# A change to a kernel

A Trainium2 kernel in raw Bass. Each change is traced through the code before it is run; then its result is given, and at the end why.

## The inputs

The reference program's inputs, by name, type and shape:

~~~text
x: float32 [16, 512, 256]
adj: int32 [16, 512, 512]
L0_gnn_attn_w: float32 [3, 512]
L0_gnn_attn_b: float32 [3]
L0_gnn_W1: float32 [3, 256, 1024]
L0_gnn_b1: float32 [3, 1024]
L0_gnn_W2: float32 [3, 1024, 256]
L0_gnn_b2: float32 [3, 256]
L0_gnn_g1: float32 [3, 256]
L0_gnn_beta1: float32 [3, 256]
L0_gnn_g2: float32 [3, 256]
L0_gnn_beta2: float32 [3, 256]
L1_gnn_W: float32 [256, 256]
L1_gnn_a: float32 [512, 1]
~~~

## The kernel

This version passes the check below. Parts that the changes do not touch are left out, as marked.

~~~python
from contextlib import ExitStack
import concourse.bass as bass
from concourse import mybir
F32 = mybir.dt.float32
F32R = mybir.dt.float32r
BF16 = mybir.dt.bfloat16
I32 = mybir.dt.int32
ALU = mybir.AluOpType
ACT = mybir.ActivationFunctionType
P = 128
EPS = 1e-5
SLOPE = 0.2
MASKED = -1e30
class Counted:
    def __init__(self, sem, per, unit):
        self.sem, self.per, self.unit = sem, per, unit
    def at(self, step, k=None):
        return step * (self.per * self.unit) + (self.per if k is None else k) * self.unit
def begun(value):
    return not isinstance(value, int) or value > 0
def gnn_program(nc, x, adj, attn_w, attn_b, W1, b1, W2, b2, g1, beta1, g2, beta2, Wl, al, out):
    B, N, D = x.shape
    LAYERS, _, F = W1.shape
    NC = N // P
    KC = D // P
    FC = F // P
    STEPS = 2 * LAYERS
    PAIRS = B // 2
    RING = 3
    LAST = LAYERS - 1
    BY_VECTOR = (1, 3, 4)
    BY_POOL = tuple(f for f in range(FC) if f not in BY_VECTOR)
    def lo_turn(f):
        return (1, BY_VECTOR.index(f) + 1) if f in BY_VECTOR else (0, BY_POOL.index(f) + 1)
    with ExitStack() as ctx:
        def sb(name, shape, dt):
            return ctx.enter_context(nc.sbuf_tensor(name, shape, dt))
        def sem(name, per=1, unit=1):
            return Counted(ctx.enter_context(nc.semaphore(name)), per, unit)
# ... lines 40 to 44 left out
        VECS = LAYERS * (FC + 2 * KC)
# ... lines 46 to 93 left out
        o_tmp = sb("o_tmp", [P, 2, D], F32)
# ... lines 95 to 111 left out
        def bank(name):
            return ctx.enter_context(nc.psum_tensor(name, [P, 512], F32))
        ps_u = [bank("ps_u0"), bank("ps_u1")]
        ps_d = [bank("ps_d0"), bank("ps_d1")]
        ps_a = [bank("ps_a0"), bank("ps_a1")]
        ps_t = [bank("ps_t0"), bank("ps_t1")]
        loaded = sem("loaded", 1, 16)
        weights_in = [sem(f"weights_in{i}", 1, 16) for i in range(2)]
# ... lines 120 to 133 left out
        mask_pe = sem("mask_pe", NC + 1)
        mask_ready = sem("mask_ready", NC + 1)
        s_ready = sem("s_ready")
        sj_bc = sem("sj_bc")
# ... lines 138 to 145 left out
        rsum_ready = sem("rsum_ready", NC)
        y_ready = sem("y_ready", NC)
        ln1_chain = sem("ln1_chain", 4)
        ln1_rstd = sem("ln1_rstd")
# ... lines 150 to 184 left out
        o_done = sem("o_done", NC)
        o_low = sem("o_low", NC)
        o_leaky = sem("o_leaky", NC)
        o_ready = sem("o_ready", NC)
        stored = [sem(f"stored{side}", NC, 16) for side in range(2)]
        block = ctx.enter_context(nc.Block())
# ... lines 191 to 195 left out
        SETUP = 4 + 4 * (LAYERS - 1) + 2 * KC
        SMALL = 10
        def staged(i):
            _, _, _, k, n = weight_loads[i]
            return stage[min(i, 1)][:, 0:k * n].rearrange("p (k n) -> p k n", k=k)
        def each_pair(engine, body):
            body(0, True, PAIRS == 1)
            if PAIRS > 2:
                with engine.Fori(1, PAIRS - 1) as pair:
                    body(pair, False, False)
            if PAIRS > 1:
                body(PAIRS - 1, False, True)
        def slots(pair, first, last):
            for layer in range(LAYERS):
                for side in range(2):
                    n = pair * STEPS + 2 * layer + side
                    final = None
                    if side == 1 and layer == LAST:
                        final = pair * 2
                    if side == 0 and layer == 0 and not first:
                        final = pair * 2 - 1
                    prepare = pair * 2 + 2 + side if layer == LAST and not last else None
                    attend = not (side == 1 and layer == LAST and last)
                    yield n, side, layer, final, prepare, attend, (layer + side) % LAYERS
        @block.sync
        def _(sp):
# ... lines 222 to 226 left out
                (w_last[:, :, 0:D], Wl.rearrange("(k p) f -> p k f", p=P)),
                (a_row, al.rearrange("(t d) o -> o t d", t=2).broadcast_to([P, 2, D])),
                (g2_row[:, :, :], g2.rearrange("(o l) d -> o l d", o=1).broadcast_to([P, LAYERS, D])),
                (beta2_row[:, :, :], beta2.rearrange("(o l) d -> o l d", o=1).broadcast_to([P, LAYERS, D])),
                (b2_two, b2.rearrange("(o l) d -> o l d", o=1).broadcast_to([2, LAYERS, D])),
                (bias_col[:, 0, :], attn_b.rearrange("(o l) -> o l", o=1).broadcast_to([P, LAYERS])),
            ]
            assert len(small) == SMALL
            def load_weights(i):
                if i >= 2:
                    sp.wait_ge(w_low.sem, w_low.at(i - 1))
                sp.dma_start(staged(i), weight_loads[i][0]).then_inc(weights_in[i % 2].sem, 16)
            def load_input(g, side, step_before):
                if step_before is not None:
                    sp.wait_ge(y_ready.sem, y_ready.at(step_before))
                sp.dma_start(x_nat[:, side, :, 0:D], x[g].rearrange("(c p) d -> p c d", p=P)).then_inc(x_loaded[side].sem, 16)
                load_adjacency(g, range(NC))
            def load_adjacency(g, chunks):
                for c in chunks:
                    if begun(self_added.at(g, c - 1)):
                        sp.wait_ge(self_added.sem, self_added.at(g, c - 1))
                    sp.dma_start(adj_in[:, c % 2, :], adj[g][c * P:(c + 1) * P, :]).then_inc(adj_loaded[c % 2].sem, 16)
            def load_residual(pair, side):
                g = pair * 2 + side
                if begun(stored[side].at(pair - 1)):
                    sp.wait_ge(stored[side].sem, stored[side].at(pair - 1))
                sp.dma_start(x_res[:, side, :, :], x[g].rearrange("(c p) d -> p c d", p=P)).then_inc(res_loaded[side].sem, 16)
            def store(g, side):
                for c in range(NC):
                    sp.wait_ge(o_ready.sem, o_ready.at(g, c + 1))
                    sp.dma_start(out[g][c * P:(c + 1) * P, :], x_res[:, side, c, :]).then_inc(stored[side].sem, 16)
            load_adjacency(0, (0, 1))
            sp.wait_ge(consts.sem, consts.at(0))
            sp.dma_start(x_nat[:, 0, :, 0:D], x[0].rearrange("(c p) d -> p c d", p=P)).then_inc(x_loaded[0].sem, 16)
            for dst, src in small:
                sp.dma_start(dst, src).then_inc(loaded.sem, 16)
            load_adjacency(0, (2, 3))
            load_weights(0)
            load_weights(1)
            load_input(1, 1, None)
            def pair_body(pair, first, last):
                for n, side, layer, final, prepare, attend, _ in slots(pair, first, last):
                    if layer == 0 and not first:
                        store(pair * 2 - 2 + side, side)
                    if first and n + 2 < len(weight_loads):
                        load_weights(n + 2)
                    if layer == LAST:
                        if first and side == 0:
                            sp.wait_ge(w_low.sem, w_low.at(len(weight_loads) - 1))
                        load_residual(pair, side)
                    if prepare is not None:
                        load_input(prepare, side, n)
            each_pair(sp, pair_body)
            for side in range(2):
                store(B - 2 + side, side)
            for side in range(2):
                sp.wait_ge(stored[side].sem, stored[side].at(PAIRS - 1))
        @block.tensor
        def _(pe):
            def columns_to_rows(dst, col):
                for c in range(NC):
                    last = pe.transpose(dst[:, c * P:(c + 1) * P], col[:, c:c + 1].broadcast_to([P, P]),
                                        ident[:, :])
                return last
            def mask_transposes(g, side, chunks):
                for c in chunks:
                    view = ps_t[c % 2][:, :].bitcast(BF16)
                    if c >= 2:
                        pe.wait_ge(mask_ready.sem, mask_ready.at(g, c - 1))
                    if c < NC:
                        pe.wait_ge(nat_ready.sem, nat_ready.at(g, c + 1))
                    for j in range(NC):
                        block = mask_nat[:, side, c, j * P:(j + 1) * P] if c < NC else diag_nat[:, j, :]
                        last = pe.transpose(view[:, j * P:(j + 1) * P], block, ident_b[:, :])
                    last.then_inc(mask_pe.sem, 1)
            def scores_row(n):
                pe.wait_ge(s_ready.sem, s_ready.at(n))
                columns_to_rows(ps_t[0], s_j).then_inc(sj_bc.sem, 1)
            def bound_rows(n):
                pe.wait_ge(row_chain.sem, row_chain.at(n))
                columns_to_rows(ps_t[0], low).then_inc(rows_bc.sem, 1)
                columns_to_rows(ps_t[1], high).then_inc(rows_bc.sem, 1)
            def attend_out(n, side, layer, g, late):
                if layer == 0:
                    pe.wait_ge(x0_ready.sem, x0_ready.at(g))
                else:
                    pe.wait_ge(x_ready.sem, x_ready.at(n - 2))
                for c in range(NC):
                    if c >= 2:
                        pe.wait_ge(y_ready.sem, y_ready.at(n, c - 1))
                    elif late is not None:
                        pe.wait_ge(o_leaky.sem, o_leaky.at(late, NC - 1 + c))
                    elif begun(y_ready.at(n - 1)):
                        pe.wait_ge(y_ready.sem, y_ready.at(n - 1))
                    for j in range(NC):
                        if c == 0:
                            pe.wait_ge(p_ready.sem, p_ready.at(n, j + 1))
                        last = pe.matmul(ps_a[c % 2][:, 0:D + 1], probs[:, j, c * P:(c + 1) * P], x_nat[:, side, j, :],
                                         start=(j == 0), stop=(j == NC - 1))
                    last.then_inc(agg_done.sem, 1)
            def turn_tokens(source, applied, turned, step):
                for c in range(NC):
                    pe.wait_ge(applied.sem, applied.at(step, c + 1))
                    for k in range(KC):
                        last = pe.transpose(ps_t[k][:, c * P:(c + 1) * P], source[:, c, k * P:(k + 1) * P], ident[:, :])
                        if c == NC - 1:
                            last.then_inc(turned.sem, 1)
            def up_first(n, layer):
# ... lines 335 to 342 left out
                for f in range(2):
# ... lines 344 to 348 left out
                    last.then_inc(u_done.sem, 1)
            def up(n, layer, f):
                pe.wait_ge(gelu_done.sem, gelu_done.at(n, f - 1))
                lhs = slice(f * P, (f + 1) * P)
                terms = [(w, h, k) for k in range(KC) for w, h in ((w1_hi, h_hi), (w1_hi, h_lo), (w1_lo, h_hi))]
                for i, (w, h, k) in enumerate(terms):
                    last = pe.matmul(ps_u[f % 2][:, :], w[:, layer, k, lhs], h[:, k, :],
                                     start=(i == 0), stop=(i == len(terms) - 1))
                last.then_inc(u_done.sem, 1)
            def residual(n, layer):
                for c in range(NC):
# ... lines 360 to 368 left out
                    pe.matmul(dst[:, cols:cols + D], ones_r[:, :], b2_parts[:, layer, :], start=False, stop=False,
                              skip_group_check=True)
            def down(n, layer, f):
                if f == 0:
                    residual(n, layer)
                by, turn = lo_turn(f)
                pe.wait_ge(lo_done[by].sem, lo_done[by].at(n, turn))
                r = f % RING
                for c in range(NC):
                    cols = (c % 2) * D
                    tok = slice(c * P, (c + 1) * P)
                    for i, (h, w) in enumerate(((gelu_hi, w2_hi), (gelu_hi, w2_lo), (gelu_lo, w2_hi))):
                        last = pe.matmul(ps_d[c // 2][:, cols:cols + D], h[:, r, tok], w[:, layer, f, :],
                                         start=False, stop=(f == FC - 1 and i == 2), skip_group_check=True)
                    if f == FC - 1 and c % 2 == 1:
                        last.then_inc(d_done.sem, 1)
                    if f < FC - 1 and c == NC - 1:
                        last.then_inc(d_used.sem, 1)
            def project(g, n):
                pe.wait_ge(g_act.sem, g_act.at(g))
                for c in range(NC):
                    if c >= 2:
                        pe.wait_ge(wh_copy.sem, wh_copy.at(g, c - 1))
                    else:
                        pe.wait_ge(y_ready.sem, y_ready.at(n, NC - 1 + c))
                    for k in range(KC):
                        last = pe.matmul(ps_a[c % 2][:, 0:D + 2], h_last[:, k, c * P:(c + 1) * P], w_last[:, k, :],
                                         start=(k == 0), stop=(k == KC - 1))
                    last.then_inc(wh_done.sem, 1)
            def final_rows(g):
                pe.wait_ge(wh_copy.sem, wh_copy.at(g))
                columns_to_rows(ps_a[1], wh[:, :, D]).then_inc(g_rows.sem, 1)
            def final_out(g, chunks):
                pe.wait_ge(wh_scaled.sem, wh_scaled.at(g))
                for c in chunks:
                    if c >= 2:
                        pe.wait_ge(o_leaky.sem, o_leaky.at(g, c - 1))
                    for j in range(NC):
                        last = pe.matmul(ps_a[c % 2][:, 0:D], probs[:, j, c * P:(c + 1) * P], wh[:, j, 0:D],
                                         start=(j == 0), stop=(j == NC - 1))
                    last.then_inc(o_done.sem, 1)
            pe.wait_ge(consts.sem, consts.at(2))
            mask_transposes(0, 0, range(NC + 1))
            pe.wait_ge(mask_ready.sem, mask_ready.at(0, NC + 1))
            scores_row(0)
            bound_rows(0)
            pe.wait_ge(loaded.sem, loaded.at(SMALL - 1))
            pe.transpose(ps_u[0][:, 0:VECS], vec_rows, ident[0:VECS, 0:VECS]).then_inc(vec_tr.sem, 1)
            attend_out(0, 0, 0, 0, None)
            mask_transposes(1, 1, range(NC + 1))
            pe.wait_ge(mask_ready.sem, mask_ready.at(1, NC + 1))
            turn_tokens(normed, ln1_apply, h_tr, 0)
            pe.wait_ge(setup_v.sem, setup_v.at(SETUP - 1))
            def regular_slot(n, side, layer, late, prepare, graph_a, layer_a):
                up_first(n, layer)
                up(n, layer, 2)
                up(n, layer, 3)
                down(n, layer, 0)
                pe.wait_ge(h_act.sem, h_act.at(n))
                if late is None:
                    scores_row(n + 1)
                down(n, layer, 1)
                up(n, layer, 4)
                if late is not None:
                    scores_row(n + 1)
                    final_out(late, range(NC))
                down(n, layer, 2)
                bound_rows(n + 1)
                up(n, layer, 5)
                down(n, layer, 3)
                up(n, layer, 6)
                attend_out(n + 1, 1 - side, layer_a, graph_a, late)
                pe.wait_ge(q_ready.sem, q_ready.at(n + 1))
                if prepare is not None:
                    mask_transposes(prepare, 0, (0, 1))
                down(n, layer, 4)
                if prepare is not None:
                    mask_transposes(prepare, 0, (2, 3))
                up(n, layer, 7)
                if prepare is not None:
                    mask_transposes(prepare, 0, (4,))
                down(n, layer, 5)
                if prepare is not None:
                    pe.wait_ge(mask_ready.sem, mask_ready.at(prepare, NC + 1))
                turn_tokens(normed, ln1_apply, h_tr, n + 1)
                down(n, layer, 6)
                down(n, layer, 7)
            def final_slot(n, side, layer, final, late, attend, graph_a, layer_a):
                up_first(n, layer)
                pe.wait_ge(h_act.sem, h_act.at(n))
                up(n, layer, 2)
                up(n, layer, 3)
                if late is not None:
                    mask_transposes(graph_a, 1, (0, 1))
                down(n, layer, 0)
                down(n, layer, 1)
                if late is not None:
                    mask_transposes(graph_a, 1, (2, 3))
                up(n, layer, 4)
                if late is not None:
                    final_out(late, (0, 1))
                    mask_transposes(graph_a, 1, (4,))
                down(n, layer, 2)
                if late is not None:
                    final_out(late, (2, 3))
                    pe.wait_ge(mask_ready.sem, mask_ready.at(graph_a, NC + 1))
                    scores_row(n + 1)
                if attend and late is None:
                    scores_row(n + 1)
                up(n, layer, 5)
                down(n, layer, 3)
                if attend:
                    bound_rows(n + 1)
                up(n, layer, 6)
                down(n, layer, 4)
                up(n, layer, 7)
                if attend:
                    attend_out(n + 1, 1 - side, layer_a, graph_a, late)
                turn_tokens(wh, lng_apply, g_tr, final)
                down(n, layer, 5)
                project(final, n + 1 if attend else n)
                final_rows(final)
                if attend:
                    turn_tokens(normed, ln1_apply, h_tr, n + 1)
                down(n, layer, 6)
                down(n, layer, 7)
            def pair_body(pair, first, last):
                for n, side, layer, final, prepare, attend, layer_a in slots(pair, first, last):
                    graph_a = pair * 2 + 1 if side == 0 else pair * 2 + 2
                    late = pair * 2 - 2 + side if layer == 0 and not first else None
                    if first and side == 0:
                        pe.wait_ge(w_high.sem, w_high.at(2 * layer + 1))
                        pe.wait_ge(w_low.sem, w_low.at(2 * layer + 1))
                    if final is None:
                        regular_slot(n, side, layer, late, prepare if side == 0 else None, graph_a, layer_a)
                    else:
                        final_slot(n, side, layer, final, late, attend, graph_a, layer_a)
            each_pair(pe, pair_body)
            final_out(B - 2, range(NC))
            turn_tokens(wh, lng_apply, g_tr, B - 1)
            pe.wait_ge(o_leaky.sem, o_leaky.at(B - 2))
            project(B - 1, B * LAYERS - 1)
            final_rows(B - 1)
            final_out(B - 1, range(NC))
        @block.scalar
        def _(act):
            def mask_copies(g, side, chunks):
                if begun(mask_g_ready.at(g - 2)):
                    act.wait_ge(mask_g_ready.sem, mask_g_ready.at(g - 2))
                for c in chunks:
                    act.wait_ge(mask_pe.sem, mask_pe.at(g, c + 1))
                    src = ps_t[c % 2][:, :].bitcast(BF16)[:, 0:N].rearrange("p (j i) -> p j i", i=P)
                    dst = mask_t[:, side, :, c * P:(c + 1) * P] if c < NC else diag_t[:, side, :, :]
                    act.activation(dst, src, ACT.Copy).then_inc(mask_ready.sem, 1)
            def input_apply(g, side):
                act.wait_ge(ln0_shift.sem, ln0_shift.at(g))
                for c in range(NC):
                    last = act.activation(x_nat[:, side, c, 0:D], x_nat[:, side, c, 0:D], ACT.Relu,
                                          bias=x0_shift[:, c:c + 1], scale=rstd[:, c:c + 1])
                last.then_inc(x0_ready.sem, 1)
            def low_row(n):
                act.wait_ge(rows_bc.sem, rows_bc.at(n, 1))
                act.activation(low_sb[:, :], ps_t[0][:, :], ACT.Copy).then_inc(low_ready.sem, 1)
            def exps(n):
                for j in range(NC):
                    act.wait_ge(q_masked[j % 2].sem, q_masked[j % 2].at(n, j // 2 + 1))
                    act.activation(probs[:, j, :], probs[:, j, :], ACT.Exp, bias=s_j2[:, j:j + 1]).then_inc(p_ready.sem, 1)
            def h_split(n, layer):
                for k in range(KC):
                    act.wait_ge(h_tr.sem, h_tr.at(n, k + 1))
                    act.activation(h_hi[:, k, :], ps_t[k][:, :], ACT.Identity,
                                   bias=beta1_col[:, layer, k:k + 1], scale=g1_col[:, layer, k:k + 1]).then_inc(hi_ready.sem, 1)
                    act.activation(h_full[:, k, :], ps_t[k][:, :], ACT.Identity, bias=beta1_col[:, layer, k:k + 1],
                                   scale=g1_col[:, layer, k:k + 1]).then_inc(h_act.sem, 1)
            def gelu(n, layer, f):
                act.wait_ge(u_done.sem, u_done.at(n, f + 1))
                by, turn = lo_turn((f - 2) % FC)
                step = n if f >= 2 else n - 1
                if begun(lo_done[by].at(step, turn)):
                    act.wait_ge(lo_done[by].sem, lo_done[by].at(step, turn))
                full = act.activation(g_full[:, f % 2, :], ps_u[f % 2][:, :], ACT.Gelu, bias=b1_col[:, layer, f:f + 1])
                if f == 0:
                    full.then_inc(gelu_done.sem, 1)
                    return
                if f >= RING:
                    act.wait_ge(d_used.sem, d_used.at(n, f - RING + 1))
                act.activation(gelu_hi[:, f % RING, :], ps_u[f % 2][:, :], ACT.Gelu,
                               bias=b1_col[:, layer, f:f + 1]).then_inc(gelu_done.sem, 1)
            def final_h(g):
                for k in range(KC):
                    act.wait_ge(g_tr.sem, g_tr.at(g, k + 1))
                    act.activation(h_last[:, k, :], ps_t[k][:, :], ACT.Relu).then_inc(g_act.sem, 1)
            def final_wh(g):
                for c in range(NC):
                    act.wait_ge(wh_done.sem, wh_done.at(g, c + 1))
                    act.activation(wh[:, c, :], ps_a[c % 2][:, 0:D + 2], ACT.Copy).then_inc(wh_copy.sem, 1)
            def final_low(g):
                act.wait_ge(g_rows.sem, g_rows.at(g))
                act.activation(low_sb[:, :], ps_a[1][:, :], ACT.Copy, scale=SLOPE).then_inc(g_low.sem, 1)
            def final_exps(g):
                for j in range(NC):
                    act.wait_ge(g_neg.sem, g_neg.at(g, j + 1))
                    act.activation(probs[:, j, :], probs[:, j, :], ACT.Exp, bias=col_neg[:, j:j + 1],
                                   accum_out=col_sum[:, j:j + 1]).then_inc(g_exp.sem, 1)
            def high_part(i):
                act.wait_ge(weights_in[i % 2].sem, weights_in[i % 2].at(i // 2))
                act.activation(weight_loads[i][1], staged(i), ACT.Copy).then_inc(w_high.sem, 1)
            mask_copies(0, 0, range(NC + 1))
            input_apply(0, 0)
            high_part(0)
# ... lines 579 to 582 left out
            exps(0)
            mask_copies(1, 1, range(NC + 1))
            act.wait_ge(vec_ready.sem, vec_ready.at(0))
            h_split(0, 0)
            def pair_body(pair, first, last):
                for n, side, layer, final, prepare, attend, layer_a in slots(pair, first, last):
                    late = pair * 2 - 2 + side if layer == 0 and not first else None
                    masks_y = pair * 2 + 1 if side == 0 and late is not None else None
                    masks_x = prepare if side == 0 else None
                    gelu(n, layer, 0)
                    gelu(n, layer, 1)
                    gelu(n, layer, 2)
                    if late is not None:
                        final_exps(late)
                    if masks_y is not None:
                        mask_copies(masks_y, 1, (0, 1))
                    if masks_y is not None:
                        mask_copies(masks_y, 1, (2, 3))
                    if attend and layer_a == 0:
                        input_apply(pair * 2 + 1 + side, 1 - side)
                    gelu(n, layer, 3)
                    if first and n + 2 < len(weight_loads):
                        high_part(n + 2)
                    gelu(n, layer, 4)
                    if masks_y is not None:
                        mask_copies(masks_y, 1, (4,))
                    if final is not None:
                        gelu(n, layer, 5)
                    if attend:
                        low_row(n + 1)
                        exps(n + 1)
                    if final is None:
                        gelu(n, layer, 5)
                    gelu(n, layer, 6)
                    if final is not None:
                        final_h(final)
                    if masks_x is not None:
                        mask_copies(masks_x, 0, (0, 1))
                    if masks_x is not None:
                        mask_copies(masks_x, 0, (2, 3))
                    gelu(n, layer, 7)
                    if final is not None:
                        final_wh(final)
                        final_low(final)
                    if masks_x is not None:
                        mask_copies(masks_x, 0, (4,))
                    if attend:
                        h_split(n + 1, layer_a)
            each_pair(act, pair_body)
            final_exps(B - 2)
            final_h(B - 1)
            final_wh(B - 1)
            final_low(B - 1)
            final_exps(B - 1)
        @block.vector
        def _(dve):
            def norm_stats(source, chain, idx):
                for c in range(NC):
                    last = dve.bn_stats(stats[:, c, :], source(c))
                last.then_inc(chain.sem, 1)
                variance(chain, idx)
            def variance(chain, idx):
                dve.wait_ge(chain.sem, chain.at(idx, 1))
                dve.tensor_tensor(mean_sum[:, :], stats[:, :, 1], stats[:, :, 4], ALU.add)
                dve.tensor_tensor(mean_gap[:, :], stats[:, :, 1], stats[:, :, 4], ALU.subtract)
                dve.scalar_tensor_tensor(out=squares[:, :], in0=stats[:, :, 2], scalar=D * EPS,
                                         in1=stats[:, :, 5], op0=ALU.add, op1=ALU.add).then_inc(chain.sem, 1)
                dve.wait_ge(chain.sem, chain.at(idx, 2))
                dve.tensor_scalar(mean[:, :], mean_sum[:, :], 0.5, None, ALU.mult)
                dve.scalar_tensor_tensor(out=gap_sq[:, :], in0=mean_gap[:, :], scalar=0.25,
                                         in1=mean_gap[:, :], op0=ALU.mult, op1=ALU.mult).then_inc(chain.sem, 1)
                dve.wait_ge(chain.sem, chain.at(idx, 3))
                dve.scalar_tensor_tensor(out=var_eps[:, :], in0=squares[:, :], scalar=1.0 / D,
                                         in1=gap_sq[:, :], op0=ALU.mult, op1=ALU.add).then_inc(chain.sem, 1)
            def prepare_masks(g, side, chunks):
                for c in chunks:
                    blk = slice(c * P, (c + 1) * P)
                    dve.wait_ge(adj_loaded[c % 2].sem, adj_loaded[c % 2].at(g, c // 2 + 1))
                    dve.tensor_scalar(mask_nat[:, side, c, :], adj_in[:, c % 2, :], 0.0, MASKED, ALU.is_le, ALU.mult)
                    dve.tensor_scalar(diag_nat[:, c, :], adj_in[:, c % 2, blk], 0.0, MASKED, ALU.is_le, ALU.mult)
                    dve.tensor_tensor(adj_self[:, :], adj_in[:, c % 2, blk], ident[:, :], ALU.add).then_inc(self_added.sem, 1)
                    dve.wait_ge(self_added.sem, self_added.at(g, c + 1))
                    dve.tensor_scalar(mask_nat[:, side, c, blk], adj_self[:, :], 0.0, MASKED,
                                      ALU.is_le, ALU.mult).then_inc(nat_ready.sem, 1)
                    dve.wait_ge(nat_ready.sem, nat_ready.at(g, c + 1))
            def prepare_x(g, side, pair, meanwhile=None, late=None):
                dve.wait_ge(x_loaded[side].sem, x_loaded[side].at(pair))
                norm_stats(lambda c: x_nat[:, side, c, 0:D], ln0_chain, g)
                if meanwhile is not None:
                    gelu_rest(meanwhile, 1)
                if late is not None:
                    final_scale(late)
                dve.wait_ge(ln0_rstd.sem, ln0_rstd.at(g))
                dve.scalar_tensor_tensor(out=x0_shift[:, :], in0=mean[:, :], scalar=-1.0, in1=rstd[:, :],
                                         op0=ALU.mult, op1=ALU.mult).then_inc(ln0_shift.sem, 1)
            def token_dots(source, row_i, row_j, init_i, init_j, to_i, to_j):
                for c in range(NC):
                    dve.tensor_tensor_reduce(junk[:, 2 * c * D:(2 * c + 1) * D], source(c), row_i, 1.0, init_i,
                                             ALU.mult, ALU.add, to_i[:, c:c + 1])
                    last = dve.tensor_tensor_reduce(junk[:, (2 * c + 1) * D:(2 * c + 2) * D], source(c), row_j, 1.0,
                                                    init_j, ALU.mult, ALU.add, to_j[:, c:c + 1])
                return last
            def neighbour_max(n, side):
# ... lines 686 to 688 left out
                for c in range(NC):
                    last = dve.tensor_tensor_reduce(junk[:, c * N:(c + 1) * N], ps_t[0][:, :], mask_nat[:, side, c, :],
                                                    1.0, -3e38, ALU.add, ALU.max, s_max[:, c:c + 1])
                last.then_inc(max_ready.sem, 1)
# ... lines 693 to 701 left out
            def bounded_scores(n, side, graph_before=None):
# ... lines 703 to 708 left out
                def masked(j):
                    dve.wait_ge(q_ready.sem, q_ready.at(n, j + 1))
                    dve.tensor_tensor(probs[:, j, :], probs[:, j, :], mask_t[:, side, j, :],
                                      ALU.add).then_inc(q_masked[1].sem, 1)
                for j in range(NC):
                    dve.scalar_tensor_tensor(out=probs[:, j, :], in0=ps_t[1][:, :], scalar=s_j8[:, j:j + 1],
                                             in1=low_sb[:, :], op0=ALU.add, op1=ALU.max).then_inc(q_ready.sem, 1)
                    if j >= 2 and j % 2 == 0:
                        masked(j - 1)
                masked(NC - 1)
            def attention_sum(n, side, final=None, prepare=None):
                for c in range(NC):
                    dve.wait_ge(agg_done.sem, agg_done.at(n, c + 1))
                    dve.reciprocal(r_sum[:, c:c + 1], ps_a[c % 2][:, D:D + 1]).then_inc(rsum_ready.sem, 1)
                    dve.wait_ge(rsum_ready.sem, rsum_ready.at(n, c + 1))
                    dve.scalar_tensor_tensor(out=normed[:, c, :], in0=ps_a[c % 2][:, 0:D],
                                             scalar=r_sum[:, c:c + 1], in1=x_nat[:, side, c, 0:D],
                                             op0=ALU.mult, op1=ALU.add).then_inc(y_ready.sem, 1)
                    dve.wait_ge(y_ready.sem, y_ready.at(n, c + 1))
                    last = dve.bn_stats(stats[:, c, :], normed[:, c, :])
                    if c == NC - 1:
                        last.then_inc(ln1_chain.sem, 1)
                    if final is not None and 2 * c < NC:
                        final_apply(final, side, (2 * c, 2 * c + 1))
                    if prepare is not None:
                        prepare_masks(prepare, 1 - side, (c,))
                variance(ln1_chain, n)
            def attention_norm(n):
                dve.wait_ge(ln1_rstd.sem, ln1_rstd.at(n))
                for c in range(NC):
                    dve.tensor_scalar(normed[:, c, :], normed[:, c, :], mean[:, c:c + 1], rstd[:, c:c + 1],
                                      ALU.subtract, ALU.mult).then_inc(ln1_apply.sem, 1)
                dve.wait_ge(ln1_apply.sem, ln1_apply.at(n))
            def h_rest(n):
                for k in range(KC):
                    dve.wait_ge(h_act.sem, h_act.at(n, k + 1))
                    dve.tensor_tensor(h_lo[:, k, :], h_full[:, k, :],
                                      h_hi[:, k, :].bitcast(F32), ALU.subtract).then_inc(h_ready.sem, 1)
                dve.wait_ge(h_ready.sem, h_ready.at(n))
            def gelu_high(n):
                dve.wait_ge(gelu_done.sem, gelu_done.at(n, 1))
                dve.tensor_copy(gelu_hi[:, 0, :], g_full[:, 0, :]).then_inc(hi0_done.sem, 1)
            def gelu_rest(n, f):
                dve.wait_ge(gelu_done.sem, gelu_done.at(n, f + 1))
                dve.tensor_tensor(gelu_lo[:, f % RING, :], g_full[:, f % 2, :],
                                  gelu_hi[:, f % RING, :].bitcast(F32), ALU.subtract).then_inc(lo_done[1].sem, 1)
            def ff_norm(n, meanwhile=()):
                def source(c):
                    return ps_d[c // 2][:, (c % 2) * D:(c % 2 + 1) * D]
# ... lines 758 to 774 left out
            def layer_scores(n, layer, side, g):
                def source(c):
                    return x_nat[:, side, c, 0:D] if layer == 0 else normed[:, c, :]
                if layer == 0:
                    dve.wait_ge(x0_ready.sem, x0_ready.at(g))
                token_dots(source, attn_row[:, layer, 0, :], attn_row[:, layer, 1, :],
                           bias_col[:, 0, layer:layer + 1], 0.0 if layer == 0 else bias_col[:, 1, layer:layer + 1],
                           s_i, s_j).then_inc(s_ready.sem, 1)
                dve.wait_ge(s_ready.sem, s_ready.at(n))
            def final_norm(g, n, side):
                dve.wait_ge(x_ready.sem, x_ready.at(n))
                norm_stats(lambda c: x_res[:, side, c, :], lng_chain, g)
            def final_apply(g, side, chunks):
                dve.wait_ge(lng_rstd.sem, lng_rstd.at(g))
                for c in chunks:
                    dve.tensor_scalar(wh[:, c, 0:D], x_res[:, side, c, :], mean[:, c:c + 1], rstd[:, c:c + 1],
                                      ALU.subtract, ALU.mult).then_inc(lng_apply.sem, 1)
                if c == NC - 1:
                    dve.wait_ge(lng_apply.sem, lng_apply.at(g))
            def final_mask(g, side):
                dve.tensor_copy(mask_g[:, :, :], mask_t[:, side, :, :]).then_inc(mask_g_ready.sem, 1)
                dve.wait_ge(mask_g_ready.sem, mask_g_ready.at(g, 1))
                for c in range(NC):
                    last = dve.tensor_copy(mask_g[:, c, c * P:(c + 1) * P], diag_t[:, side, c, :])
                last.then_inc(mask_g_ready.sem, 1)
                dve.wait_ge(mask_g_ready.sem, mask_g_ready.at(g, 2))
            def final_bounded(g, first_chunk):
                def scores(j):
                    dve.scalar_tensor_tensor(out=probs[:, j, :], in0=ps_a[1][:, :], scalar=sg_j8[:, j:j + 1],
                                             in1=low_sb[:, :], op0=ALU.add, op1=ALU.max).then_inc(g_q.sem, 1)
                def greatest(j):
                    dve.tensor_tensor_reduce(probs[:, j, :], probs[:, j, :], mask_g[:, j, :], 1.0,
                                             -3e38, ALU.add, ALU.max, col_max[:, j:j + 1]).then_inc(g_max.sem, 1)
                def negate(j):
                    dve.wait_ge(g_max.sem, g_max.at(g, j + 1))
                    dve.tensor_scalar(col_neg[:, j:j + 1], col_max[:, j:j + 1], -1.0, None, ALU.mult).then_inc(g_neg.sem, 1)
                scores(first_chunk)
                dve.wait_ge(g_q.sem, g_q.at(g, first_chunk + 1))
                scores(first_chunk + 1)
                greatest(first_chunk)
                dve.wait_ge(g_q.sem, g_q.at(g, first_chunk + 2))
                negate(first_chunk)
                greatest(first_chunk + 1)
                negate(first_chunk + 1)
            def final_begin(g, n):
                dve.wait_ge(g_low.sem, g_low.at(g))
                dve.wait_ge(g_rows.sem, g_rows.at(g))
                dve.tensor_scalar(sg_j8[:, :], wh[:, :, D + 1], 1.0 - SLOPE, None, ALU.mult).then_inc(sg_scaled.sem, 1)
                dve.wait_ge(sg_scaled.sem, sg_scaled.at(g))
                dve.wait_ge(agg_done.sem, agg_done.at(n))
                final_bounded(g, 0)
            def final_scale(g):
                dve.wait_ge(g_exp.sem, g_exp.at(g))
                dve.reciprocal(col_r[:, :], col_sum[:, :]).then_inc(g_r.sem, 1)
                dve.wait_ge(g_r.sem, g_r.at(g))
                for c in range(NC):
                    last = dve.tensor_scalar(wh[:, c, 0:D], wh[:, c, 0:D], col_r[:, c:c + 1], None, ALU.mult)
                last.then_inc(wh_scaled.sem, 1)
            def final_leaky(g, chunks):
                for c in chunks:
                    dve.wait_ge(o_done.sem, o_done.at(g, c + 1))
                    if c >= 2:
                        dve.wait_ge(o_ready.sem, o_ready.at(g, c - 1))
                    dve.tensor_scalar(o_tmp[:, c % 2, :], ps_a[c % 2][:, 0:D], SLOPE, None, ALU.mult).then_inc(o_low.sem, 1)
                    dve.wait_ge(o_low.sem, o_low.at(g, c + 1))
                    dve.tensor_tensor(o_tmp[:, c % 2, :], ps_a[c % 2][:, 0:D], o_tmp[:, c % 2, :],
                                      ALU.max).then_inc(o_leaky.sem, 1)
            dve.wait_ge(consts.sem, consts.at(2))
# ... lines 843 to 848 left out
            def step(instruction):
                instruction.then_inc(setup_v.sem, 1)
                count[0] += 1
                dve.wait_ge(setup_v.sem, setup_v.at(count[0] - 1))
# ... lines 853 to 870 left out
            assert count[0] == SETUP
            attention_sum(0, 0, prepare=1)
            attention_norm(0)
            h_rest(0)
            def pair_body(pair, first, last):
                for n, side, layer, final, prepare, attend, layer_a in slots(pair, first, last):
                    other = 1 - side
                    graph_a = pair * 2 + 1 if side == 0 else pair * 2 + 2
# ... lines 879 to 887 left out
                    if attend and layer_a == 0:
                        prepare_x(graph_a, other, pair + side, n if late is None else None, late)
                    if prepare is not None and side == 1:
                        prepare_masks(prepare, side, (0, 1))
                    if attend:
                        layer_scores(n + 1, layer_a, other, graph_a)
# ... lines 894 to 897 left out
                    if late is not None and side == 1:
                        final_scale(late)
                    if late is not None and side == 0:
                        gelu_rest(n, 3)
                        final_leaky(late, range(NC))
                    if attend:
                        neighbour_max(n + 1, other)
                    if late is not None and side == 1:
                        final_leaky(late, range(NC))
                    if final is None:
                        gelu_rest(n, 3)
                    gelu_rest(n, 4)
                    if attend:
                        bounded_scores(n + 1, other, late)
                    if layer == LAST and side == 0:
                        final_mask(pair * 2, 0)
                    if final is not None:
                        final_norm(final, n - 1, other)
                    if attend:
                        attention_sum(n + 1, other, final, prepare if side == 0 else None)
                        attention_norm(n + 1)
                    else:
                        final_apply(final, other, range(NC))
                    if prepare is not None and side == 1:
                        prepare_masks(prepare, side, (2, 3))
                    if final is not None:
                        final_begin(final, n + 1 if attend else n)
                    if attend:
                        h_rest(n + 1)
            each_pair(dve, pair_body)
            ff_norm(B * LAYERS - 1)
            final_bounded(B - 2, 2)
            final_mask(B - 1, 1)
            final_scale(B - 2)
            final_leaky(B - 2, range(NC))
            final_norm(B - 1, B * LAYERS - 1, 1)
            final_apply(B - 1, 1, range(NC))
            final_begin(B - 1, B * LAYERS - 1)
            final_bounded(B - 1, 2)
            final_scale(B - 1)
            final_leaky(B - 1, range(NC))
        @block.gpsimd
        def _(pool):
            def inverse_root(chain, idx, done):
                pool.wait_ge(chain.sem, chain.at(idx))
                pool.tensor_tensor(rstd[:, :], var_eps[:, :], minus_half[:, :], ALU.pow).then_inc(done.sem, 1)
            def layer_input(n, side, layer, step=None):
                pool.wait_ge(ln2_apply.sem, ln2_apply.at(n))
                row = g2_row[:, layer:layer + 1, :].broadcast_to([P, NC, D])
                if layer < LAST:
                    target = x_nat[:, side, :, 0:D]
                    pool.tensor_tensor(target, normed[:, :, :], row, ALU.mult).then_inc(x_scaled.sem, 1)
                    pool.wait_ge(x_scaled.sem, x_scaled.at(n))
                    shift = beta2_row[:, layer:layer + 1, :].broadcast_to([P, NC, D])
                    pool.tensor_tensor(target, target, shift, ALU.add).then_inc(x_ready.sem, 1)
                else:
                    if step is not None:
                        gelu_rest(step, 2)
                    pool.tensor_tensor(normed[:, :, :], normed[:, :, :], row, ALU.mult).then_inc(x_scaled.sem, 1)
                    pool.wait_ge(x_scaled.sem, x_scaled.at(n))
                    pool.tensor_tensor(x_res[:, side, :, :], x_res[:, side, :, :], normed[:, :, :],
                                       ALU.add).then_inc(x_ready.sem, 1)
            def residual_shift(pair, side):
                g = pair * 2 + side
                pool.wait_ge(res_loaded[side].sem, res_loaded[side].at(pair))
                row = beta2_row[:, LAST:LAST + 1, :].broadcast_to([P, NC, D])
                pool.tensor_tensor(x_res[:, side, :, :], x_res[:, side, :, :], row, ALU.add).then_inc(res_beta.sem, 1)
                pool.wait_ge(res_beta.sem, res_beta.at(g))
            def gelu_rest(n, f):
                if f == 0:
                    pool.wait_ge(hi0_done.sem, hi0_done.at(n))
                else:
                    pool.wait_ge(gelu_done.sem, gelu_done.at(n, f + 1))
                pool.tensor_tensor(gelu_lo[:, f % RING, :], g_full[:, f % 2, :],
                                   gelu_hi[:, f % RING, :].bitcast(F32), ALU.subtract).then_inc(lo_done[0].sem, 1)
            def mask_scores(n, side):
                for j in range(0, NC, 2):
                    pool.wait_ge(q_ready.sem, q_ready.at(n, j + 1))
                    pool.tensor_tensor(probs[:, j, :], probs[:, j, :], mask_t[:, side, j, :],
                                       ALU.add).then_inc(q_masked[0].sem, 1)
            def final_add(g, side):
                for c in range(NC):
                    pool.wait_ge(o_leaky.sem, o_leaky.at(g, c + 1))
                    pool.tensor_tensor(x_res[:, side, c, :], x_res[:, side, c, :], o_tmp[:, c % 2, :],
                                       ALU.add).then_inc(o_ready.sem, 1)
            pool.memset(ident[:, :], 0.0)
            pool.memset(ones_f, 1.0)
# ... lines 985 to 994 left out
            def low_part(i):
                pool.wait_ge(w_high.sem, w_high.at(i))
                pool.tensor_tensor(weight_loads[i][2], staged(i), weight_loads[i][1].bitcast(F32),
                                   ALU.subtract).then_inc(w_low.sem, 1)
# ... lines 999 to 1003 left out
            def pair_body(pair, first, last):
                for n, side, layer, final, prepare, attend, layer_a in slots(pair, first, last):
                    other = 1 - side
                    graph_a = pair * 2 + 1 if side == 0 else pair * 2 + 2
                    late = pair * 2 - 2 + side if layer == 0 and not first else None
                    begins = first and side == 0 and layer == 0
                    if not begins:
                        inverse_root(ln2_chain, n - 1, ln2_rstd)
                    gelu_rest(n, 0)
                    if attend and layer_a == 0:
                        inverse_root(ln0_chain, graph_a, ln0_rstd)
                    if final is not None:
                        layer_input(n - 1, other, LAST, n)
                    else:
                        if not begins:
                            layer_input(n - 1, other, layer - 1 + side)
                        gelu_rest(n, 2)
                    if late is not None:
                        final_add(late, side)
                    if attend:
                        mask_scores(n + 1, other)
                    if final is not None:
                        inverse_root(lng_chain, final, lng_rstd)
                    gelu_rest(n, 5)
                    gelu_rest(n, 6)
                    if first and n + 2 < len(weight_loads):
                        low_part(n + 2)
                    if layer == LAST:
                        residual_shift(pair, side)
                    if attend:
                        inverse_root(ln1_chain, n + 1, ln1_rstd)
                    gelu_rest(n, 7)
            each_pair(pool, pair_body)
            inverse_root(ln2_chain, B * LAYERS - 1, ln2_rstd)
            final_add(B - 2, 0)
            layer_input(B * LAYERS - 1, 1, LAST)
            inverse_root(lng_chain, B - 1, lng_rstd)
            final_add(B - 1, 1)
_INS = ["x", "adj", "L0_gnn_attn_w", "L0_gnn_attn_b", "L0_gnn_W1", "L0_gnn_b1", "L0_gnn_W2", "L0_gnn_b2",
        "L0_gnn_g1", "L0_gnn_beta1", "L0_gnn_g2", "L0_gnn_beta2", "L1_gnn_W", "L1_gnn_a"]
def kernel(**inputs):
    import numpy as np
    import concourse.bacc as bacc
    from concourse.bass_utils import run_bass_kernel_spmd
    nc = bacc.Bacc("TRN2", target_bir_lowering=False, num_devices=1)
    arrays, args = {}, []
    for name in _INS:
        array = np.ascontiguousarray(inputs[name])
        arrays[f"{name}_dram"] = array
        args.append(nc.dram_tensor(f"{name}_dram", array.shape, mybir.dt.from_np(array.dtype),
                                   kind="ExternalInput").ap())
    out = nc.dram_tensor("out_dram", arrays["x_dram"].shape, F32, kind="ExternalOutput").ap()
    gnn_program(nc, *args, out)
    result = run_bass_kernel_spmd(nc, [arrays], core_ids=[0])
    return result.results[0]["out_dram"]
~~~

## The check

Each version is built for the chip and then run in the instruction-level simulator with its race detector on. The run must end, and the outputs must be finite and agree with the reference within bounds. A version can fail by a data race, a semaphore race, a deadlock, NaN or inf, wrong values, a read of memory that it has not written, or a refusal by the build. The simulator fills memory that was never written with NaN and refuses most reads of bytes that still belong to an earlier tile. The race detector takes semaphore waits and drains, with what follows from them, as order. Queue order serves between TensorE's matmuls and transposes, except in the row-tile case below; on another engine it does not order a compute instruction's write after an earlier compute instruction's read, whatever the distance. It also counts as data races, when nothing orders them, two engines on one PSUM bank and 32-partition quadrant, reads included; two matmuls from different row tiles of one tiling mode into one bank and quadrant; and two Pool instructions in which different Q7 cores both read or both write the same 16 partitions, the cores being counted from each operand's start partition. A wait on an engine's compute instruction covers its earlier compute instructions. Most reads of SBUF or PSUM bytes last written under another tensor's name are refused, padding included.

## Change 1, to the kernel above

~~~diff
--- before.py
+++ after.py
@@ -258,9 +258,9 @@
             load_adjacency(0, (0, 1))
             sp.wait_ge(consts.sem, consts.at(0))
             sp.dma_start(x_nat[:, 0, :, 0:D], x[0].rearrange("(c p) d -> p c d", p=P)).then_inc(x_loaded[0].sem, 16)
+            load_adjacency(0, (2, 3))
             for dst, src in small:
                 sp.dma_start(dst, src).then_inc(loaded.sem, 16)
-            load_adjacency(0, (2, 3))
             load_weights(0)
             load_weights(1)
             load_input(1, 1, None)
@@ -288,9 +288,9 @@
                     last = pe.transpose(dst[:, c * P:(c + 1) * P], col[:, c:c + 1].broadcast_to([P, P]),
                                         ident[:, :])
                 return last
-            def mask_transposes(g, side, chunks):
+            def mask_transposes(g, side, chunks, bank=None):
                 for c in chunks:
-                    view = ps_t[c % 2][:, :].bitcast(BF16)
+                    view = (ps_t[c % 2] if bank is None else bank)[:, :].bitcast(BF16)
                     if c >= 2:
                         pe.wait_ge(mask_ready.sem, mask_ready.at(g, c - 1))
                     if c < NC:
@@ -439,17 +439,19 @@
                 up(n, layer, 6)
                 attend_out(n + 1, 1 - side, layer_a, graph_a, late)
                 pe.wait_ge(q_ready.sem, q_ready.at(n + 1))
-                if prepare is not None:
+                if prepare is None:
+                    down(n, layer, 4)
+                    up(n, layer, 7)
+                    down(n, layer, 5)
+                else:
+                    down(n, layer, 4)
                     mask_transposes(prepare, 0, (0, 1))
-                down(n, layer, 4)
-                if prepare is not None:
+                    up(n, layer, 7)
                     mask_transposes(prepare, 0, (2, 3))
-                up(n, layer, 7)
-                if prepare is not None:
-                    mask_transposes(prepare, 0, (4,))
-                down(n, layer, 5)
-                if prepare is not None:
-                    pe.wait_ge(mask_ready.sem, mask_ready.at(prepare, NC + 1))
+                    down(n, layer, 5)
+                    pe.wait_ge(y_ready.sem, y_ready.at(n + 1))
+                    mask_transposes(prepare, 0, (4,), ps_a[0])
+                    pe.wait_ge(mask_ready.sem, mask_ready.at(prepare, NC))
                 turn_tokens(normed, ln1_apply, h_tr, n + 1)
                 down(n, layer, 6)
                 down(n, layer, 7)
@@ -512,12 +514,12 @@
             final_out(B - 1, range(NC))
         @block.scalar
         def _(act):
-            def mask_copies(g, side, chunks):
+            def mask_copies(g, side, chunks, bank=None):
                 if begun(mask_g_ready.at(g - 2)):
                     act.wait_ge(mask_g_ready.sem, mask_g_ready.at(g - 2))
                 for c in chunks:
                     act.wait_ge(mask_pe.sem, mask_pe.at(g, c + 1))
-                    src = ps_t[c % 2][:, :].bitcast(BF16)[:, 0:N].rearrange("p (j i) -> p j i", i=P)
+                    src = (ps_t[c % 2] if bank is None else bank)[:, :].bitcast(BF16)[:, 0:N].rearrange("p (j i) -> p j i", i=P)
                     dst = mask_t[:, side, :, c * P:(c + 1) * P] if c < NC else diag_t[:, side, :, :]
                     act.activation(dst, src, ACT.Copy).then_inc(mask_ready.sem, 1)
             def input_apply(g, side):
@@ -618,14 +620,14 @@
                         final_h(final)
                     if masks_x is not None:
                         mask_copies(masks_x, 0, (0, 1))
+                    gelu(n, layer, 7)
                     if masks_x is not None:
                         mask_copies(masks_x, 0, (2, 3))
-                    gelu(n, layer, 7)
                     if final is not None:
                         final_wh(final)
                         final_low(final)
                     if masks_x is not None:
-                        mask_copies(masks_x, 0, (4,))
+                        mask_copies(masks_x, 0, (4,), ps_a[0])
                     if attend:
                         h_split(n + 1, layer_a)
             each_pair(act, pair_body)
@@ -929,12 +931,13 @@
             final_bounded(B - 2, 2)
             final_mask(B - 1, 1)
             final_scale(B - 2)
+            final_norm(B - 1, B * LAYERS - 1, 1)
             final_leaky(B - 2, range(NC))
-            final_norm(B - 1, B * LAYERS - 1, 1)
             final_apply(B - 1, 1, range(NC))
             final_begin(B - 1, B * LAYERS - 1)
             final_bounded(B - 1, 2)
             final_scale(B - 1)
+            dve.wait_ge(o_ready.sem, o_ready.at(B - 2))
             final_leaky(B - 1, range(NC))
         @block.gpsimd
         def _(pool):
@@ -1035,9 +1038,9 @@
                     gelu_rest(n, 7)
             each_pair(pool, pair_body)
             inverse_root(ln2_chain, B * LAYERS - 1, ln2_rstd)
-            final_add(B - 2, 0)
             layer_input(B * LAYERS - 1, 1, LAST)
             inverse_root(lng_chain, B - 1, lng_rstd)
+            final_add(B - 2, 0)
             final_add(B - 1, 1)
 _INS = ["x", "adj", "L0_gnn_attn_w", "L0_gnn_attn_b", "L0_gnn_W1", "L0_gnn_b1", "L0_gnn_W2", "L0_gnn_b2",
         "L0_gnn_g1", "L0_gnn_beta1", "L0_gnn_g2", "L0_gnn_beta2", "L1_gnn_W", "L1_gnn_a"]
~~~

### Trace

1. The hunks, in order.
 - sync prologue: `load_adjacency(0, (2, 3))` moves ahead of the `small` loads (adj_in, adj_loaded, self_added, loaded).
 - PE `mask_transposes` gains `bank=None`, which replaces ps_t[c % 2].
 - PE `regular_slot` with prepare: new order down 4, chunks 0-1, up 7, chunks 2-3, down 5, wait y_ready(n+1), chunk 4 into ps_a[0], then wait mask_ready(prepare, NC) where it was NC+1.
 - ACT `mask_copies` gains `bank`.
 - ACT slot: gelu 7 moves between copies 0-1 and 2-3; copy 4 reads ps_a[0].
 - DVE tail: `final_norm(B-1)` moves before `final_leaky(B-2)`; a wait on o_ready(B-2) is added before `final_leaky(B-1)`.
 - Pool tail: `final_add(B-2, 0)` moves after `layer_input` and the lng `inverse_root`.

2. Sync prologue. For c=2 the queue waits self_added ≥ 1, for c=3 ≥ 2. The `small` loads now sit behind these waits. Could DVE need `loaded` before it adds chunks 0 and 1? `prepare_masks` uses adj_in, ident and adj_loaded; chunks 0-1 and x[0] are still issued first. PE runs `mask_transposes(0, 0, range(NC + 1))` before its `loaded` wait. DVE's opening order (lines 843 to 848) is left out, so this stays unseen; no printed line shows a cycle. Chunks 0 and 2 share adj_loaded[0], but chunk 2 is issued only after self_added(0,1), which follows DVE's wait for chunk 0; two DMAs are never in flight on that semaphore.

3. Which slot takes the new path? `prepare` reaches `regular_slot` only for side 0, and slots sets it only at layer == LAST and not last. Both PE and ACT (`masks_x = prepare if side == 0`) therefore use ps_a[0] in the same slot n, once per pair except the last. The name `bank` shadows the allocator only locally.

4. Who holds ps_a[0] when chunk 4 is transposed? `attend_out(n+1)` wrote it for c=0 and 2; DVE reads it with `reciprocal` and the y_ready instruction. `y_ready.at(n + 1)` is (n+2)*4, so all four are complete, and waiting on the later instruction covers the reciprocals. No DVE read of the bank remains. Bytes: 4×128 bf16 are 1 KiB of a 2 KiB bank, whole aligned words, same tensor name through bitcast.

5. Does that wait make a cycle? Before it PE waits nat_ready(prepare, 4) for chunk 3. DVE issues that in `attention_sum` at c=3, after y_ready for c=3 and a wait on it. The new wait is implied by one already met. `prepare_masks` needs adj_loaded; sync issues those after y_ready(n), a previous step. No cycle.

6. gelu 7 against the new PE order. PE: down 4 needs lo_done[1] turn 3, given by DVE's `gelu_rest(n, 4)` before bounded_scores. Chunks 0-1 fill ps_t after q_ready(n+1). up 7 needs gelu_done(n,6), which is gelu 5, ahead of gelu 6 on ACT. ACT: copies 0-1 meet mask_pe 1-2; gelu 7 needs u_done 8 (up 7, already issued), d_used 5 (down 4, earlier) and lo_done of f=5 from Pool, which needs gelu 5 and p-independent `mask_scores`. PE chunks 2-3 need mask_ready 1 and 2, from copies 0-1, ahead of gelu 7. down 5 needs that same Pool result. Everything advances.

7. Is NC enough before `turn_tokens`? It overwrites ps_t[0] and ps_t[1]. The last ps_t readers are now copies 2 and 3, so mask_ready 4 covers both. Chunk 4's own wait, mask_ready(g,3), is weaker than needed for nothing, as its bank differs. ACT increments mask_ready alone and in order, graph after graph, so no ambiguous meeting. Meanwhile ACT reads ps_a[0], while PE writes ps_t and ps_d: separate banks.

8. Can PE overwrite ps_a[0] before copy 4 ends? The next slot is side 1, LAST, a `final_slot` with late None. It waits `h_act.at(n)` for the new n, produced by `h_split`, which ACT issues after copy 4; the wait covers earlier ACT instructions. Only afterwards come `attend_out` and `project`. DVE's next ps_a[0] read waits agg_done. Closed.

9. Other data that leaned on the removed mask_ready NC+1 wait: diag_t and diag_nat. The next diag_nat writer is `prepare_masks(prepare, 1, (0, 1))` in the next DVE slot; before it `h_rest(n + 1)` waits h_act, after ACT's wait for mask_pe 5, hence after PE read diag_nat. diag_t is read by `final_mask` a pair later, after DVE has waited the same h_act.

10. Tail cycle check. DVE: final_scale(B-2), then `final_norm` waits x_ready(last). Pool: `layer_input` waits ln2_apply, from the earlier `ff_norm` (body left out, partly), and no longer waits o_leaky first. Pool's lng root needs four lng_chain counts: one from bn_stats, three from `variance`, all before `final_leaky(B-2)`. Then `final_add(B-2)` answers the o_ready waits for c=2, 3. PE's `final_out(B-2)` needs wh_scaled, already given, and o_leaky. No cycle.

11. Same-engine WAR from the moved `final_norm`. stats, mean and var_eps are rewritten; their readers are ff_norm's variance, its apply, and Pool's ln2 root. x_ready follows ln2_apply and earlier Pool work, so all are ordered. mean and rstd then survive `final_leaky`, which touches neither, until `final_apply` after lng_rstd. wh is overwritten only after `final_leaky` has met all four o_done, so PE's reads are finished.

12. o_tmp. Chunks 0-1 of `final_leaky(B-1)` have no wait on Pool's reads of o_tmp. x_ready used to follow `final_add(B-2)`; it no longer does. The added `dve.wait_ge(o_ready.sem, o_ready.at(B - 2))` covers all four adds. x_res sides 0 and 1 are disjoint, `final_add(B-2)` waits o_leaky after DVE's side 0 reads, and stores wait o_ready.

13. Weighing. The riskiest new access is chunk 4 through ps_a[0]: y_ready(n+1) closes its start and h_act of the next slot closes its end. The o_tmp reuse is closed by the added wait. What remains is the unseen DVE opening in step 2, which offers no shown fault. The forecast is a pass.

Verdict before the run: it passes the check (chance of passing: 85 in 100).

### Result

The version passed the check.

## Why change 1 passed

A near version failed with a data race:

~~~text
RaceCondition: Single-core race (core 0)
WRITE(o_tmp) without proper synchronization with prior op READ(o_tmp) which is Pool instruction #654, but this WRITE is only synchronized with Pool instructions through #653.
Prior Instruction I-10976 :  PL TensorTensor wait:S[o_leaky]>=59 out=[dt.float32@x_res_set+512:[[2048, 128], [1, 256]]] in=[dt.float32@x_res_set+512:[[2048, 128], [1, 256]], dt.float32@o_tmp_set:[[512, 128], [1, 256]]] op=AluOpType.add  update:S[o_ready]++1
[cut]
~~~

From that version to this one:

~~~diff
--- before.py
+++ after.py
@@ -259,7 +259,7 @@
             sp.wait_ge(consts.sem, consts.at(0))
             sp.dma_start(x_nat[:, 0, :, 0:D], x[0].rearrange("(c p) d -> p c d", p=P)).then_inc(x_loaded[0].sem, 16)
+            load_adjacency(0, (2, 3))
             for dst, src in small:
                 sp.dma_start(dst, src).then_inc(loaded.sem, 16)
-            load_adjacency(0, (2, 3))
             load_weights(0)
             load_weights(1)
@@ -938,4 +938,5 @@
             final_bounded(B - 1, 2)
             final_scale(B - 1)
+            dve.wait_ge(o_ready.sem, o_ready.at(B - 2))
             final_leaky(B - 1, range(NC))
         @block.gpsimd
~~~

The weakest place is `o_tmp`, two slots shared by DVE and Pool. In the first kernel `final_norm(B - 1, ...)` stood after `final_leaky(B - 2, ...)` and waited on `x_ready`. Pool raised `x_ready` after `final_add(B - 2, 0)`, so that wait covered every Pool read of `o_tmp`. Change 1 moves both calls and thereby removes that cover.

The near version shows the gap. Its message names a Pool read with `S[o_leaky]>=59`. With four counts per graph, 59 = 14·4 + 3: graph 14, chunk 2, slot 0. The write is ordered only through #653, likely chunk 1's add, which `final_leaky` reaches at c=3 through `o_ready.at(g, c - 1)`. The writing instruction is cut from the message; it is likely chunk 0 of `final_leaky(B - 1)`, which has no `o_ready` wait since that wait needs `c >= 2`.

The line `dve.wait_ge(o_ready.sem, o_ready.at(B - 2))` waits for 60 if B is 16, so all four adds are complete. The deciding rule comes from the check, the code and the message: a write by one engine over bytes another engine reads must be ordered after the last read, by semaphore waits and drains or what follows from them; here it is a semaphore wait that covers the last read.

Elsewhere, chunk 4's transpose into `ps_a[0]` starts after `y_ready.at(n + 1)`, and later use of the bank follows `h_act`.

On a chip. No chip run of this version is shown, and a pass in the simulator leaves that open.

The trace in hindsight. Step 12 decided it: it saw that `x_ready` no longer follows `final_add(B-2)` and that the added wait covers all four adds, which the near version's race confirms. Step 2 left DVE's opening (not printed) open; the simulator pass settles that the moved adjacency loads do not deadlock there. Step 10 leaned on the partly left-out body of `ff_norm`; the run also shows no cycle in the new tail.

To carry over. When a call that waits on another engine is moved earlier, list every buffer its wait protected by transitivity, and check that the first chunks of a ring reused by the next call still have a wait covering the other engine's last reads.
